# A change to a kernel

A Trainium2 kernel in Tile. Each change is traced through the code before it is run; then its result is given, and at the end why.

## The inputs

From the reference program:

~~~python
kernel_name = 'mk_seq_postln_d1_jaxref_r4_43dfb8'
~~~

The reference program's inputs, by name, type and shape:

~~~text
L0_attn_x: float32 [8, 1024, 256]
L0_attn_Wq: float32 [256, 1024]
L0_attn_bq: float32 [1024]
L0_attn_Wk: float32 [256, 1024]
L0_attn_bk: float32 [1024]
L0_attn_Wv: float32 [256, 1024]
L0_attn_bv: float32 [1024]
L0_attn_Wo: float32 [1024, 256]
L0_attn_bo: float32 [256]
L0_ffn_in_proj_w: float32 [768, 256]
L0_ffn_in_proj_b: float32 [768]
L0_ffn_out_proj_w: float32 [256, 256]
L0_ffn_out_proj_b: float32 [256]
L0_ffn_ln1_g: float32 [256]
L0_ffn_ln1_b: float32 [256]
L0_ffn_ln2_g: float32 [256]
L0_ffn_ln2_b: float32 [256]
L0_ffn_wg: float32 [256, 8]
L0_ffn_w1: float32 [8, 256, 1024]
L0_ffn_b1: float32 [8, 1024]
L0_ffn_w2: float32 [8, 1024, 256]
L0_ffn_b2: float32 [8, 256]
~~~

## The kernel

This version passes the check below. Parts that the changes do not touch are left out, as marked.

~~~python
from contextlib import ExitStack
import concourse.bass as bass
import concourse.tile as tile
from concourse import mybir
from concourse.masks import make_identity, make_upper_triangular
from concourse._compat import with_exitstack
FP = mybir.dt.float32
BF = mybir.dt.bfloat16
I32 = mybir.dt.int32
ET = mybir.EngineType
AF = mybir.ActivationFunctionType
ALU = mybir.AluOpType
AX = mybir.AxisListType
PSUM = bass.MemoryType.PSUM
P = 128
D = 256
DC = D // P
H1, C1 = 16, 64
HID = H1 * C1
L, N = 8, 1024
NT = L * N // P
NJ = N // P
# ... lines 23 to 25 left out
PB = P // L
HW2 = 64
RW = 2 * D + 1
EARLY = 2
# ... lines 30 to 32 left out
def fused_kernel(ctx: ExitStack, tc: tile.TileContext, a: dict, out: bass.AP):
    nc = tc.nc
    const = ctx.enter_context(tc.tile_pool(name="const", bufs=1))
    small = ctx.enter_context(tc.tile_pool(name="small", bufs=4))
    ident = const.tile([P, P], FP, name="ident")
    make_identity(nc, ident)
# ... lines 39 to 44 left out
    def norm_scalars(r, rs=None):
# ... lines 46 to 51 left out
        if rs is None:
# ... lines 53 to 55 left out
    both = ctx.enter_context(tc.tile_pool(name="both", bufs=1))
    share = {
        "wk": both.tile([P, DC, HID], FP, name="wk"),
        "wq": both.tile([P, DC, HID], FP, name="wq"),
        "wv": both.tile([P, DC, HID], FP, name="wv"),
        "bias": both.tile([P, 2, HID + 4 * E], FP, name="bias"),
        "V": both.tile([P, 2, H1, 4, 32], FP, name="V0"),
        "R": both.tile([P, 4, 8, C1], FP, name="R0"),
        "bqk": both.tile([P, 4], FP, name="bqk"),
        "in_b_v": both.tile([P, D + E], FP, name="row_in_b_v"),
        "wg": both.tile([P, DC, E], FP, name="wg"),
        "ww": both.tile([P, DC, 3, E], FP, name="ww"),
        "wrow": both.tile([P, 2, E], FP, name="wrow"),
        "mean": both.tile([P, E], FP, name="mean"),
        **{n: both.tile([P, DC], FP, name=f"col_{n}") for n in ("ln1_g", "ln1_b", "out_b")},
        "rep": both.tile([P, L, PB], BF, name="rep"),
        "other": both.tile([P, L, PB], BF, name="other"),
    }
    view = {
        "wi": share["wk"][:, :, : 3 * D + E],
        "x": [
            share["wq"].rearrange("p c (l d) -> p (c l) d", d=D),
            share["R"].rearrange("p c h i -> p (c h i)").rearrange("p (l d) -> p l d", d=D),
        ],
        "xT": share["wv"].rearrange("p c (b l n) -> p c b l n", l=L, n=PB),
        "qk": share["V"].rearrange("p j h u c -> p (j h u c)").rearrange("p (c w n) -> p c w n", c=DC, w=2),
# ... lines 82 to 85 left out
    V = matrix(share["V"], "j h u c")
    view["experts"] = [
        [matrix(share["wk"], "c f"), matrix(share["wq"], "c f")],
        [matrix(share["wv"], "c f"), matrix(share["bias"], "k f")[:, :FC, :]],
        [V[:, :FC, :], V[:, FC:, :]],
    ]
    phase_a(tc, a, ident, x1_d, norm_scalars, share, view)
# ... lines 93 to 102 left out
    phase_b(tc, a, ident, x1_d, rows_d, lg_d, keep, norm_scalars, share, view)
    phase_c(tc, a, ident, rows_d, keep, out, view)
# ... lines 105 to 123 left out
    nc.gpsimd.memset(new("quarter", [P, 1]), 0.25 * EPS)
def phase_a(tc, a, ident, x1_d, norm_scalars, share, view):
    nc = tc.nc
    G = 4
    NR = 4
    T0, TC = 352, 320
    own = slice(T0, T0 + TC)
    nb = TC // 32
    levels = {
        "A": [(16, 0, nb // 2)],
        "B": [(16, nb // 2, nb // 2)],
        "C": [(8, 0, 2 * nb)],
        "F": [(4, 0, 4 * nb), (2, 0, 8 * nb), (1, 0, 16 * nb), (0, 0, TC)],
    }
    both_heads = ((0, 0, 64, True), (1, 0, 64, True))
    last_heads = ((2, 0, 64, True), (3, 0, 64, True))
    whole = {0: both_heads, 1: last_heads, 2: tuple((h, 1, 32, True) for h in range(4))}
    plan = {
        0: whole,
        1: {0: both_heads, 2: ((0, 1, 32, True), (2, 0, 32, False), (3, 0, 32, False))},
        2: {
            1: ((2, 0, 32, False), (3, 0, 64, True)),
            2: ((0, 0, 32, False), (1, 0, 32, False), (2, 1, 32, True), (3, 1, 32, True)),
        },
        3: whole,
# ... lines 149 to 152 left out
    with (
        tc.tile_pool(name="aw", bufs=1) as wp,
        tc.tile_pool(name="ax", bufs=2) as xp,
        tc.tile_pool(name="aone", bufs=1) as op,
        tc.tile_pool(name="atok", bufs=2) as tp,
        tc.tile_pool(name="apair", bufs=3, space=PSUM) as pq,
        tc.tile_pool(name="aps", bufs=1, space=PSUM) as pps,
        tc.manual_schedule(),
    ):
# ... lines 162 to 180 left out
        for to, of, n in ((0, 0, 2), (2, 5, 3), (5, 2, 3)):
            nc.scalar.dma_start(bv[:, to : to + n], bv_c[:, of : of + n], allow_slow_non_contiguous=True)
# ... lines 183 to 193 left out
        )
        for u in range(4):
            r = slice(32 * u, 32 * u + 32)
            nc.vector.tensor_copy(sel[r], ident[r, None, r].to_broadcast([32, 4, 32]))
            nc.vector.tensor_copy(late[r], tri[r, r])
        HH = HID // 2
        lim = {}
        for n, big in (("hi", 3e38), ("lo", -3e38)):
            lim[n] = wp.tile([P, HH], BF, name=f"lim_{n}")
# ... lines 203 to 209 stand in the diff
        )
        nc.vector.tensor_scalar(minus, minus, odd, -1.0, ALU.mult, ALU.mult)
        NV = 2 * H1 - TC // C1
        Rs, Ls, Vs = [], [], []
        for i in range(2):
            Ls.append(wp.tile([P, 16, 4, 32], FP, name=f"L{i}"))
            R = wp.tile([P, 4, 8, C1], FP, name=f"R{i}") if i else share["R"]
            nc.gpsimd.memset(R, 0.0)
            Rs.append(R)
            V = wp.tile([P, NV, 4, 32], FP, name=f"V{i}") if i else share["V"].rearrange("p j h u c -> p (j h) u c")[:, :NV]
            nc.gpsimd.memset(V, 0.0)
            for aa in range(4):
                nc.gpsimd.memset(V[32 * aa : 32 * aa + 32, :, :, 8 * aa + 4 : 8 * aa + 5], 1.0)
            Vs.append(V)
        def preset(i):
            nc.vector.tensor_copy(Ls[i], minus[:, None, :, None].to_broadcast([P, 16, 4, 32]))
        preset(0)
        event = wp.tile([1, 1], FP, name="event")
        wait = mybir.DependencyInfo(mybir.DependencyClass.Sync, mybir.DependencyReason.DATA)
        nd = wp.tile([P, 2, HID], FP, name="nd")
        Ss = [wp.tile([P, 4, 2 * G, C1], FP, name=f"S{i}") for i in range(2)]
        nc.gpsimd.memset(Ss[0][:, :, 2 * G - 2 :, 0:32], 0.0)
        nc.gpsimd.memset(Ss[1][:, :, :3, 0:32], 0.0)
        part = {w: wp.tile([P, 2, TC // 2], FP, name=f"part{w}") for w in (16, 8, 4, 2, 1)}
# ... lines 234 to 239 stand in the diff
            k = state["k", t]
            cols = slice(half * 512, half * 512 + 512)
            ps = pps.tile([P, 512], FP, name="ps")
            for c in range(DC):
                nc.tensor.matmul(ps, xT_of[t][:, c, :], w["k"][:, c, cols], start=c == 0, stop=c == DC - 1)
            nc.vector.tensor_tensor(k[:, cols], ps, bias["k"][:, cols], ALU.add)
        def proj_v(t, half):
            if half == 0:
                state["vT", t] = op.tile([P, HID // P, P], FP, name="vT")
            vT = state["vT", t]
            ps = pps.tile([P, 512], FP, name="ps")
            for i in range(4):
                ch = 4 * half + i
# ... lines 253 to 260 left out
            nc.vector.tensor_tensor(
                vT[:, 4 * half : 4 * half + 4, :],
                ps.rearrange("p (i t) -> p i t", i=4),
                bv[:, 4 * half : 4 * half + 4, None].to_broadcast([P, 4, P]),
                ALU.add,
            )
        def spread_v(t, ww, half):
            src = state["vT", t].rearrange("p i (w u a b) -> p i w u a b", w=2, u=4, a=4)
            for qd in (2 * half, 2 * half + 1):
# ... lines 270 to 278 stand in the diff
            cols = slice(half * 512, half * 512 + 512)
            ps = pps.tile([P, 512], FP, name="ps")
            for c in range(DC):
                nc.tensor.matmul(ps, xT_of[t][:, c, :], w["q"][:, c, cols], start=c == 0, stop=c == DC - 1)
            nc.vector.scalar_tensor_tensor(
                qm[:, 0, cols], ps, C1**-0.5, bias["q"][:, cols], ALU.mult, ALU.add
            )
        def extrema(t, half):
            if half == 0:
                state["qm", t] = xp.tile([P, 2, HID], FP, name="qm")
            k = state["k", t]
            cols = slice(half * HH, half * HH + HH)
# ... lines 291 to 324 stand in the diff
        def gather(r):
            one = nc.gpsimd.memset(event, 0.0)
            for _, dma in state["moved"]:
                tc.add_manual_dep(one.ins, dma.ins.name, wait, reason="operands")
            state["ready", r % 2] = one, state["moved"]
        def scores(t, c, which):
            r = c // 2
            R, Lt = Rs[r % 2], Ls[r % 2]
            h0 = (c % 2) * G
            pair = [pq.tile([P, 2, 512], FP, name="pair") for _ in range(2)]
            bank = [pair[u // 2][:, u % 2, :] for u in range(4)]
            work = plan[c % 4][which]
            n = max(w[2] for w in work)
            starts, at = {}, 0
            for h, jb, m, mask in work:
                starts[h] = at
                at += 4 * m
            fill = [starts[w[0]] for w in work if w[3]]
            masked = [w[0] for w in work if w[3]]
            a0, a1 = fill[0], fill[-1] + 4 * n
            for h, jb, m, mask in sorted(work, key=lambda w: w[3]):
                if h == masked[0]:
                    for u in range(4):
                        pr = slice(32 * u, 32 * u + 32)
                        nc.tensor.matmul(
                            bank[u][:, a0:a1].rearrange("p (n i) -> p n i", i=n)[:, :, 0:32],
                            sel[pr].rearrange("p a j -> p (a j)"),
                            late[pr, None, :].to_broadcast([32, (a1 - a0) // n, 32]),
# ... lines 353 to 356 left out
                for u in range(4):
                    pr = slice(32 * u, 32 * u + 32)
                    one = nc.tensor.matmul(
                        bank[u][:, starts[h] : starts[h] + 4 * m].rearrange("p (b i) -> p b i", i=m),
                        Lt[pr, 2 * (h0 + h) + jb].rearrange("p a j -> p (a j)"),
                        R[pr, :, h0 + h, 64 - m :],
# ... lines 363 to 366 left out
                    ready, moved = state["ready", r % 2]
                    tc.add_manual_dep(one.ins, ready.ins.name, wait, reason="operands")
                    for part_, dma in moved:
                        if part_ is None or part_ == u:
                            tc.declare_no_dep(one.ins, dma.ins, reason="waited for by the event")
            es = spare.pop(0)
            for i in range(2):
                nc.scalar.activation(es[i][:, :, :at], pair[i][:, :, :at], AF.Exp)
            state["e", t, c, which] = es, starts
        def sums(t, c, which):
            ww, g = divmod(c, 4)
# ... lines 378 to 383 left out
            for h in heads:
# ... lines 385 to 389 left out
                spans.append((at, width))
                at += 4 * width
                for x, (k, (_, jb, n, _)) in enumerate(todo):
                    e, starts = state["e", t, c, k]
                    for u in range(4):
                        nc.tensor.matmul(
                            dst[32 * u : 32 * u + 32, :, width - n :],
                            Vs[ww][:, H1 * jb + v, u, :],
# ... lines 398 to 402 left out
            last = alone or which == 1 and g not in inner
            if not alone:
                spare.append(state.pop(("e", t, c, which))[0])
            if last:
                spare.append(state.pop(("e", t, c, 2))[0])
# ... lines 408 to 411 left out
            to = G * (g % 2) + heads[0]
            pieces = [(0, 2)] if spans[0][1] == spans[1][1] else [(0, 1), (1, 1)]
            for x, nh in pieces:
                start, width = spans[x]
                nc.scalar.copy(
                    S[:, :, to + x : to + x + nh, C1 - width :].rearrange("p b h i -> p h b i"),
# ... lines 418 to 421 left out
            if last and g % 2 == 1:
                state["back"] = ww, g
                if c != 1:
                    bring_back(t)
        def bring_back(t):
            ww, g = state["back"]
            S, h0 = Ss[g // 2], g * G
            tok = nd[64 * ww : 64 * ww + 64].rearrange("(x b) s f -> x b s f", b=4)
            Sx = S.rearrange("(x b) c h i -> x b c (h i)", b=8)
            cols = slice((h0 - G) * C1, (h0 + G) * C1)
            for b in range(4):
                nc.gpsimd.dma_start(tok[:, b, 0, cols], Sx[:, b, b, :])
            nc.gpsimd.dma_start(nd[64 * ww : 64 * ww + 64, 1, cols], Sx[:, 4])
        def token_v(t, ps):
            for i in range(2):
                nc.tensor.transpose(ps[:, (2 + i) * P : (3 + i) * P], state["vT", t][:, HID // P - 2 + i, :], ident)
            state["vt", t] = op.tile([P, TC], FP, name="vt")
            state["pv", t] = ps
        def token_v_more(t, ps, at):
            for x, (ch, r) in enumerate(((2, slice(96, 128)), (5, slice(0, 32)))):
                nc.tensor.matmul(
                    ps[:, at + 32 * x : at + 32 * x + 32],
                    state["vT", t][:, slot[ch], :],
                    ident[:, r],
# ... lines 446 to 448 left out
        def token_v_more_out(t, ps, at):
            for x in range(2):
                nc.scalar.copy(
                    state["vt", t][:, (TC - 32) * x : (TC - 32) * x + 32], ps[:, at + 32 * x : at + 32 * x + 32]
                )
        def token_v_out(t):
            nc.scalar.copy(state["vt", t][:, 32 : TC - 32], state["pv", t][:, 2 * P :])
        def token_row(row, level, second):
            w, b, nb = level
            if w:
                return row.rearrange("p (b z i) -> p b z i", z=2, i=w)[:, b : b + nb, second, :]
            return row
        def token_tiles(t, n):
            tiles = []
            flat, at = None, 0
            for w, b, nb in levels[n]:
                if w > 1:
                    if flat is None:
                        size = sum(x * x * y for x, _, y in levels[n] if x > 1)
                        flat = (tp if n != "F" else op).tile([P, size], FP, name="s" if n != "F" else "s4")
                    s = flat[:, at : at + nb * w * w].rearrange("p (b i j) -> p b i j", b=nb, i=w)
                    at += nb * w * w
                else:
                    s = part[w][:, 1, :]
                    s = s[:, :, None] if w else s
                tiles.append(s)
            state["s", t, n] = flat, tiles
        def token_scores(t, n):
            token_tiles(t, n)
            for level, s in zip(levels[n], state["s", t, n][1]):
                w = level[0]
                k, q = token_row(state["k", t][:, own], level, 0), token_row(state["qm", t][:, 0, own], level, 1)
# ... lines 481 to 487 stand in the diff
                m = token_row(state["qm", t][:, 1, own], level, 1)
# ... lines 489 to 496 stand in the diff
            for level, s in zip(levels[n], tiles):
# ... lines 498 to 512 stand in the diff
        def token_sums(t, n):
            for level, s in zip(levels[n], state["s", t, n][1]):
# ... lines 515 to 537 stand in the diff
            state["attT", t] = op.tile([P, HID // P, P], FP, name="attT")
            ps = pq.tile([P, 2, 512], FP, name="pair").rearrange("p a (c t) -> p (a c) t", t=P)
            for c in range(HID // P):
                nc.tensor.transpose(ps[:, c, :], state["att", t][:, c * P : (c + 1) * P], ident)
            nc.scalar.copy(state["attT", t], ps)
        def residual(t):
            xr = op.tile([P, D], FP, name="xr")
            nc.sync.dma_start(xr, x_d[:, t, :])
            state["xr", t] = xr
        def residual_bias(t):
# ... lines 548 to 561 left out
        def output(t, half):
            attT, ps = state["attT", t], state["po", t]
            for c in range(4 * half, 4 * half + 4):
# ... lines 565 to 567 left out
            if half == 1:
# ... lines 569 to 571 left out
        def normal(t):
# ... lines 573 to 590 left out
        def lead_mask():
# ... lines 592 to 594 left out
            for h in range(2):
                r = slice(h * HW2, h * HW2 + PB)
                nc.vector.tensor_copy(rep[r], ident[r, None, r].to_broadcast([PB, L, PB]))
# ... lines 598 to 600 left out
        def lead_logits():
            def column(n):
                return share[n][:, :, None].to_broadcast([P, DC, E])
            ww, wg, mean, wrow = (share[n] for n in ("ww", "wg", "mean", "wrow"))
            ones = share["wk"][:, 0, HID - P :]
            nc.vector.memset(ones, 1.0)
            w = ww[:, :, 0, :]
# ... lines 608 to 612 left out
            nc.vector.tensor_tensor(w, w, mean[:, None, :].to_broadcast([P, DC, E]), ALU.subtract)
            nc.vector.tensor_copy(view["wi"][:, :, 3 * D :], w)
            nc.vector.tensor_tensor(ww[:, :, 1, :], w, column("out_b"), ALU.mult)
            nc.vector.tensor_tensor(ww[:, :, 2, :], wg, column("ln1_b"), ALU.mult)
            for c in range(DC):
                nc.tensor.matmul(
                    ps[:, 1, : 2 * E],
                    ones,
                    ww[:, c, 1:, :].rearrange("p k e -> p (k e)"),
# ... lines 622 to 626 left out
        def lead_turn(k):
            ps = pq.tile([P, 2, 512], FP, name="pair")
            for i in range(4):
                for c in range(DC):
                    n = 2 * (i % 2) + c
                    nc.tensor.transpose(
                        ps[:, i // 2, n * P : (n + 1) * P], view["x"][0][:, 4 * k + i, c * P : (c + 1) * P], ident
# ... lines 634 to 639 left out
        def lead_qk(c, which):
# ... lines 641 to 643 left out
            for half in range(2):
                for d in range(DC):
                    nc.tensor.matmul(
                        ps[:, half, :],
                        view["wi"][:, d, ch * P : (ch + 1) * P],
                        xT[:, d, half * 512 : half * 512 + 512],
# ... lines 650 to 659 left out
        def lead_v(k):
# ... lines 661 to 671 left out
            nc.vector.tensor_tensor(
                view["v"][:, 2 * k : 2 * k + 2, :],
                ps[:, :, : D + E],
                share["in_b_v"][:, None, :].to_broadcast([P, 2, D + E]),
# ... lines 676 to 686 left out
                (lead_v, 0),
                (lead_v, 1),
                (lead_qk, 1, 0),
                (lead_qk, 1, 1),
                (lead_v, 2),
                (lead_v, 3),
            ],
        }
        between = {
# ... lines 696 to 727 stand in the diff
                return
            which, fn, *args = job
            tt = t + {"+": 1, "": 0, "-": -1, "--": -2, "all": 0}[which]
            if 0 <= tt < NT or which == "all":
                fn(tt, *args)
        proj_k(0, 0)
        extrema(0, 0)
        proj_q(0, 0)
        products(0, 0)
        maxima(0, 0)
# ... lines 738 to 742 left out
        proj_v(0, 1)
        spread_v(0, 0, 0)
        spread_v(0, 0, 1)
        token_v(0, pps.tile([P, 512], FP, name="ps"))
        token_v_more(0, state["pv", 0], 0)
        token_v_more_out(0, state["pv", 0], 0)
        token_v_out(0)
        preset(1)
        extrema(0, 1)
# ... lines 752 to 757 stand in the diff
            live, more = t < NT, t + 1 < NT
# ... lines 759 to 766 stand in the diff
                    gather((c + 1) // 2 % 4)
                if live and c % 2 == 0 and c < 6:
                    build(t, c // 2 + 1)
                elif c == 6 and more:
                    build(t + 1, 0)
                if before is not None:
                    sums(*before)
                    before = None
                if c == 6 and t + 2 < NT:
# ... lines 776 to 778 left out
                for job in fill_a.get(c, ()):
                    side(t, job)
                for fn, *args in lead.get((t, c), ()):
# ... lines 782 to 784 left out
                for job in middle.get(c, ()):
                    side(t, job)
                side(t, between.get(c))
# ... lines 788 to 794 left out
                for job in fill_b.get(c, ()):
                    side(t, job)
        normal(NT - 1)
# ... lines 798 to 800 left out
def phase_b(tc, a, ident, x1_d, rows_d, lg_d, keep, norm_scalars, share, view):
    nc = tc.nc
    HW = 64
    B = P // L
    NB = P // B
    with (
        tc.tile_pool(name="bw", bufs=1) as wp,
        tc.tile_pool(name="bgroup", bufs=2) as gp,
        tc.tile_pool(name="bx", bufs=1) as xp,
        tc.tile_pool(name="bwork", bufs=2) as kp,
        tc.tile_pool(name="bsc", bufs=2, space=PSUM) as p2,
        tc.tile_pool(name="bps", bufs=1, space=PSUM) as p1,
        tc.tile_pool(name="bfill", bufs=3, space=PSUM) as pf,
        tc.manual_schedule(),
    ):
        wi, bqk, rep, other = view["wi"], share["bqk"], share["rep"], share["other"]
        ww, wrow = share["ww"], share["wrow"]
        rows = {"in_b_v": share["in_b_v"]}
        for n in ("out_b", "ln1_g", "ln1_b", "ln2_b"):
            rows[n] = wp.tile([P, D + E], FP, name=f"row_{n}")
            nc.scalar.dma_start(rows[n][:, :D], a[n].partition_broadcast(P))
# ... lines 822 to 830 left out
        G = {("x", 0): view["x"][0], ("x", 1): view["x"][1], ("qk", 0): view["qk"], ("v", 0): view["v"]}
# ... lines 832 to 835 left out
        def beside():
            ps = pf.tile([P, 512], FP, name="fill")
            for k in range(DC):
                for c in range(DC):
                    nc.tensor.matmul(
                        ps[:, k * E : (k + 1) * E],
                        outw[:, c, k * P : (k + 1) * P],
                        ww[:, c, 0, :],
# ... lines 844 to 850 left out
        def turn_x(j, l0):
# ... lines 852 to 855 left out
            for l in range(2):
                for c in range(DC):
                    n = 2 * l + c
                    nc.tensor.transpose(
                        ps[:, n * P : (n + 1) * P], G["x", j][:, l0 + l, c * P : (c + 1) * P], ident
                    )
            for l, copy in enumerate((nc.vector.tensor_copy, nc.scalar.copy)):
                copy(
                    G["xT", j][:, :, :, l0 + l, :],
                    ps[:, l * D : (l + 1) * D].rearrange("p (c b n) -> p c b n", c=DC, n=B),
                )
        def project_qk(j, c, which, half):
            xT = G["xT", j].rearrange("p c b l n -> p c (b l n)")
            cols = slice(half * 512, half * 512 + 512)
            ch = which * DC + c
            ps = pf.tile([P, 512], FP, name="fill")
            for d in range(DC):
                nc.tensor.matmul(
                    ps, wi[:, d, ch * P : (ch + 1) * P], xT[:, d, cols], start=d == 0, stop=d == DC - 1
                )
            nc.scalar.activation(
                G["qk", j][:, c, which, cols],
# ... lines 878 to 882 left out
        def project_v(j, b):
# ... lines 884 to 891 left out
            nc.vector.tensor_tensor(G["v", j][:, b, :], ps[:, : D + E], rows["in_b_v"], ALU.add)
            if b == NB - 1:
                move_logits(j)
        def move_logits(j):
            for l in range(L):
                nc.sync.dma_start(
                    lg_d[j].rearrange("(b n) l e -> l n b e", n=B)[l],
                    G["v", j][l * B : (l + 1) * B, :, D:],
# ... lines 900 to 902 left out
        def scores(j, c, ib):
# ... lines 904 to 906 left out
            for h in range(2):
                nc.tensor.matmul(
                    sc[:, h, :].rearrange("p (b k) -> p b k", b=4),
                    rep[prs[h]].rearrange("p l n -> p (l n)"),
                    other[prs[h]].rearrange("p l n -> p (l n)")[:, None, :].to_broadcast([HW, 4, P]),
# ... lines 912 to 915 left out
            for b in range(4):
                cols = slice((4 * ib + b) * P, (4 * ib + b + 1) * P)
                for h in range(2):
                    nc.tensor.matmul(
                        sc[:, h, b * P : (b + 1) * P],
                        qk[prs[h], c, 0, cols],
                        qk[prs[h], c, 1, cols],
# ... lines 923 to 927 left out
            nc.vector.tensor_reduce(mx, sc.rearrange("p h (b k) -> p (h b) k", b=4), AX.X, ALU.max)
# ... lines 929 to 932 left out
        def weights(state, half):
            sc, mx, s, sm = state
            for g in range(4 * half, 4 * half + 4):
                nc.scalar.activation(
                    s[:, g, :],
                    sc[:, g // 4, (g % 4) * P : (g % 4 + 1) * P],
                    AF.Exp,
# ... lines 940 to 942 left out
        def normed(state):
            sc, mx, s, sm = state
            nc.vector.reciprocal(sm, sm)
            nc.vector.tensor_tensor(s, s, sm[:, :, None].to_broadcast([P, 8, P]), ALU.mult)
        def turn_s(state):
            pt, s = state[0], state[2]
            for g in range(8):
                nc.tensor.transpose(pt[:, g // 4, (g % 4) * P : (g % 4 + 1) * P], s[:, g, :], ident)
# ... lines 951 to 953 left out
        def weighted(j, c, ib, sT):
# ... lines 955 to 968 left out
            nc.scalar.copy(
                G["oT", j][:, c, :, 64 * ib : 64 * ib + 64].rearrange("p l (b n) -> p b l n", n=B),
                ps.rearrange("p (b l n) -> p b l n", b=4, n=B),
            )
        def residual(j, l0):
            xb = kp.tile([P, 2, D], FP, name="xb")
            nc.gpsimd.tensor_tensor(
                xb, G["x", j][:, l0 : l0 + 2, :], rows["out_b"][:, None, :D].to_broadcast([P, 2, D]), ALU.add
            )
            G["xb", j, l0] = xb
        def output(j, l):
# ... lines 980 to 993 left out
            scalars.append(norm_scalars(r, G["rs", j][:, l : l + 1]))
        def normal(j, l0):
# ... lines 996 to 998 left out
            for l in range(2):
                mean, rs = sc[l]
                nc.vector.scalar_tensor_tensor(
                    y[:, l, :], r[:, l, :], mean, rows["ln1_g"][:, :D], ALU.subtract, ALU.mult
                )
                nc.vector.scalar_tensor_tensor(
                    y[:, l, :], y[:, l, :], rs, rows["ln1_b"][:, :D], ALU.mult, ALU.add
                )
            nc.gpsimd.tensor_tensor(
                yx[:, :, D:],
                G["x", j][:, l0 : l0 + 2, :],
                rows["ln2_b"][:, None, :D].to_broadcast([P, 2, D]),
# ... lines 1011 to 1013 left out
        def over_experts(v):
            return v[:, :, None].to_broadcast([P, L, E])
        def exps(j):
            lg = G["lg", j]
            nc.vector.tensor_tensor(lg, lg, over_experts(G["rs", j]), ALU.mult)
            nc.vector.tensor_tensor(lg, lg, wrow[:, None, 1, :].to_broadcast([P, L, E]), ALU.add)
            top = kp.tile([P, L], FP, name="top")
            nc.vector.tensor_reduce(top, lg, AX.X, ALU.max)
            nc.vector.tensor_tensor(lg, lg, over_experts(top), ALU.subtract)
            nc.scalar.activation(lg, lg, AF.Exp)
        def choice(j):
            lg = G["lg", j]
            total = kp.tile([P, L], FP, name="total")
            nc.vector.tensor_reduce(total, lg, AX.X, ALU.add)
            nc.vector.reciprocal(total, total)
            nc.vector.tensor_tensor(lg, lg, over_experts(total), ALU.mult)
            gate = kp.tile([P, L, 1], FP, name="gate")
            nc.vector.tensor_reduce(gate[:, :, 0], lg, AX.X, ALU.max)
            nc.sync.dma_start(rows_v[j][:, :, 2 * D :], gate, allow_slow_non_contiguous=True)
            rank = keep["rank"][:, None, :].to_broadcast([P, L, E])
            nc.vector.tensor_tensor(lg, lg, over_experts(gate[:, :, 0]), ALU.is_equal)
            nc.vector.tensor_tensor(lg, lg, rank, ALU.mult)
            nc.vector.tensor_reduce(red_v[:, j], lg, AX.X, ALU.max)
            nc.vector.tensor_tensor(hot_v[:, j], rank, over_experts(red_v[:, j]), ALU.is_equal)
        def load_expert(e, piece, w1=True):
            f0 = piece * 2 * P
            G["we", e, piece] = []
            for n in ("w1", "w2") if w1 else ("w2",):
                w = kp.tile([P, 2, D], FP, name=n)
                src = a["w1T" if n == "w1" else n][e, f0 : f0 + 2 * P, :]
                nc.sync.dma_start(w, src.rearrange("(c p) d -> p c d", p=P))
                G["we", e, piece].append(w)
# ... lines 1046 to 1073 left out
        def fills(j):
# ... lines 1075 to 1078 left out
            X = 0 <= j < E - EARLY
            def put(part, ok, fn, *args):
                if ok:
                    o[part].append((fn, *args))
            last = j == NJ
# ... lines 1084 to 1093 left out
            put(0, X, expert_bias, EARLY + j, 0)
            put(0, N, project_qk, nxt, 0, 0, 0)
            put(0, O, normal, prv, 0)
# ... lines 1097 to 1102 left out
            put(1, O, normal, prv, 2)
            put(1, O, output, prv, 4)
            put(1, X, expert_bias, EARLY + j, 1)
# ... lines 1106 to 1110 left out
            put(2, O, normal, prv, 4)
# ... lines 1112 to 1114 left out
            put(2, X, expert_bias, EARLY + j, 2)
# ... lines 1116 to 1118 left out
            put(2, O and not last, normal, prv, 6)
# ... lines 1120 to 1123 left out
            put(3, X, expert_bias, EARLY + j, 3)
            put(3, N, project_qk, nxt, 1, 1, 0)
            put(3, O, choice, prv)
            put(3, last, normal, prv, 6)
# ... lines 1128 to 1134 left out
        before = None
        for j in range(NJ + 1):
            parts = fills(j)
            for n in range(4):
                work = list(parts[n])
                def some(k):
                    for _ in range(k):
                        if work and not (n == 0 and before and work[0][0] is output):
                            fn, *args = work.pop(0)
                            fn(*args)
                live = 0 <= j < NJ
                e = {(NJ - 1, 1): EARLY, (NJ - 1, 2): EARLY + 2, (NJ, 0): EARLY + 1}.get((j, n))
                if e is not None:
                    for w, name in zip(view["experts"][e % 3], ("w1T", "w2")):
# ... lines 1149 to 1174 left out
def phase_c(tc, a, ident, rows_d, keep, out, view):
    nc = tc.nc
    ST = CAP // P
    Q = 4
    NQ = NT // Q
    with (
        tc.tile_pool(name="cone", bufs=1) as op,
        tc.tile_pool(name="cwork", bufs=4) as kp,
        tc.tile_pool(name="crow", bufs=6) as gp,
        tc.tile_pool(name="cnorm", bufs=3) as np_,
        tc.tile_pool(name="cp", bufs=3, space=PSUM) as pp,
        tc.tile_pool(name="cw", bufs=1, space=PSUM) as pw,
        tc.tile_pool(name="cq", bufs=4, space=PSUM) as pq,
        tc.manual_schedule(),
    ):
        hot, red, first, place = keep["hot"], keep["red"], keep["first"], keep["place"]
        flat = hot.rearrange("p e t -> p (e t)")
# ... lines 1192 to 1196 left out
        wait = mybir.DependencyInfo(mybir.DependencyClass.Sync, mybir.DependencyReason.DATA)
        def load(e, halves=(0, 1), behind=None):
            if 0 in halves:
                ex[e] = view["experts"][e % 3]
            for h in halves:
                fs = slice(h * FC // 2, (h + 1) * FC // 2)
                for w, n in zip(ex[e], ("w1T", "w2")):
                    one = nc.sync.dma_start(w[:, fs, :], a[n][e].rearrange("(c p) d -> p c d", p=P)[:, fs, :])
                    if behind is not None:
                        tc.add_manual_dep(one.ins, behind.ins.name, wait, reason="transfers in turn with the rows")
# ... lines 1207 to 1235 left out
        nc.tensor.matmul(p_in, keep["before"], flat, start=True, stop=True)
# ... lines 1237 to 1252 left out
        nc.tensor.matmul(p_over[:, :NT], keep["before"], over, start=True, stop=True)
# ... lines 1254 to 1300 left out
        K, KD = 8, 2
        p_tok = pq.tile([P, 512], FP, name="pr")
        column = keep["column"]
        for k in range(NT // K):
# ... lines 1305 to 1319 left out
            both = np_.tile([P, K, 2, NT], BF, name="both")
# ... lines 1321 to 1359 left out
        def turned(q, pair):
            g = st["g", q]
            pt = pp.tile([P, 512], FP, name="ps")
            for i in range(2):
                for c in range(DC):
                    n = 2 * i + c
                    last = nc.tensor.transpose(
# ... lines 1367 to 1395 left out
        def spread(q, k, i, row):
            turn = q + 1 + k
            if turn not in moments:
                moments[turn] = kp.tile([P, 2, Q, 2], FP, name="mv"), set()
# ... lines 1400 to 1441 left out
        def normed(k, q):
            src, dst = st["zn"[k], q], np_.tile([P, Q, D], FP, name="no"[k])
# ... lines 1444 to 1455 left out
        def scatter(q, i):
# ... lines 1457 to 1459 left out
            one = nc.gpsimd.indirect_dma_start(
# ... lines 1461 to 1539 left out
~~~

## The check

Each version is built for the chip and then run in the instruction-level simulator with its race detector on. The run must end, and the outputs must be finite and agree with the reference within bounds. A version can fail by a data race, a semaphore race, a deadlock, NaN or inf, wrong values, a read of memory that it has not written, or a refusal by the build. The simulator fills memory that was never written with NaN and refuses most reads of bytes that still belong to an earlier tile. Tile gives a tile its slot at its first write; tiles of one tag take their slots in the order in which the code first writes them, while other ready work may be reordered; a deadlock over slots is found when the kernel is built. The race detector takes semaphore waits and drains, with what follows from them, as order. Queue order serves between TensorE's matmuls and transposes, except in the row-tile case below; on another engine it does not order a compute instruction's write after an earlier compute instruction's read, whatever the distance. It also counts as data races, when nothing orders them, two engines on one PSUM bank and 32-partition quadrant, reads included; two matmuls from different row tiles of one tiling mode into one bank and quadrant; and two Pool instructions in which different Q7 cores both read or both write the same 16 partitions, the cores being counted from each operand's start partition. A wait on an engine's compute instruction covers its earlier compute instructions. Most reads of SBUF or PSUM bytes last written under another tensor's name are refused, padding included.

## Change 1, to the kernel above

~~~diff
--- before.py
+++ after.py
@@ -203,7 +203,7 @@
             nc.vector.memset(lim[n], big)
             nc.vector.memset(lim[n].rearrange("p (h c) -> p h c", c=C1)[:, :, 0:1], -big)
         odd = wp.tile([P, 1], FP, name="odd")
-        nc.vector.tensor_reduce(odd, ident.rearrange("p (t s) -> p s t", s=2)[:, 1, :], AX.X, ALU.add)
+        nc.vector.tensor_reduce(odd, ident.rearrange("p (t s b) -> p s t b", s=2, b=4)[:, 1], AX.XY, ALU.add)
         minus = wp.tile([P, 4], FP, name="minus")
         nc.vector.tensor_reduce(
             minus, ident.rearrange("p (u a e) -> p a u e", u=4, a=4), AX.XY, ALU.add
@@ -234,6 +234,10 @@
         corner = share["V"].rearrange("p j h u c -> p (j h u c)")[:, NV * P :].rearrange("p (s f) -> p s f", s=2)
         part[0] = corner
         state = {}
+        def shared(one):
+            state["last"] = one
+        def behind(one):
+            tc.add_manual_dep(one.ins, state["last"].ins.name, wait, reason="shared port")
         def proj_k(t, half):
             if half == 0:
                 state["k", t] = xp.tile([P, HID], FP, name="k")
@@ -270,9 +274,11 @@
                 r, at, n = qd // 2, H1 * (qd % 2), 8 - qd % 2 * (2 + qd // 2)
                 V = Vs[ww][:, at + r : at + r + 2 * n - 1 : 2].rearrange("p i u (a b) -> p i u a b", a=4)
                 for aa in range(4):
-                    nc.vector.tensor_copy(
-                        V[32 * aa : 32 * aa + 32, :, :, aa, 0:4],
-                        src[32 * qd : 32 * qd + 32, :n, ww, :, aa, :],
+                    shared(
+                        nc.vector.tensor_copy(
+                            V[32 * aa : 32 * aa + 32, :, :, aa, 0:4],
+                            src[32 * qd : 32 * qd + 32, :n, ww, :, aa, :],
+                        )
                     )
         def proj_q(t, half):
             qm = state["qm", t]
@@ -291,34 +297,33 @@
             hi = state["qm", t][:, 1, cols]
             nc.vector.tensor_tensor_scan(hi, lim["hi"], k[:, cols], 0.0, ALU.min, ALU.max)
             lo = op.tile([P, HH], FP, name="lo")
-            state["scan", t, half] = nc.vector.tensor_tensor_scan(lo, lim["lo"], k[:, cols], 0.0, ALU.max, ALU.min)
+            shared(nc.vector.tensor_tensor_scan(lo, lim["lo"], k[:, cols], 0.0, ALU.max, ALU.min))
             state["lo", t, half] = lo
         def products(t, half):
             qm = state["qm", t]
             cols = slice(half * HH, half * HH + HH)
             hi, lo = qm[:, 1, cols], state["lo", t, half]
-            nc.gpsimd.tensor_tensor(hi, hi, qm[:, 0, cols], ALU.mult)
+            behind(nc.gpsimd.tensor_tensor(hi, hi, qm[:, 0, cols], ALU.mult))
             nc.gpsimd.tensor_tensor(lo, lo, qm[:, 0, cols], ALU.mult)
         def maxima(t, half):
             hi, lo = state["qm", t][:, 1, half * HH : half * HH + HH], state["lo", t, half]
-            nc.vector.tensor_tensor(hi, hi, lo, ALU.max)
+            shared(nc.vector.tensor_tensor(hi, hi, lo, ALU.max))
         def build(t, r):
             ww, g = divmod(r, 2)
             cols = slice(g * 512, g * 512 + 512)
             tok = slice(64 * ww, 64 * ww + 64)
-            R = Rs[r % 2].rearrange("(x b s) c h i -> x b s c (h i)", b=4, s=2)
+            R = Rs[r % 2].rearrange("(y b) c h i -> y b c (h i)", b=4)
             q = state["qm", t][tok].rearrange("(x b) s f -> x b s f", b=4)
             moved = []
             for b in range(4):
-                for s in range(2):
-                    moved.append((None, nc.gpsimd.dma_start(R[:, b, s, b, :], q[:, b, s, cols])))
-            Lt = Ls[r % 2].rearrange("(u a b s) g c j -> u a b s g c j", u=4, a=4, b=4)
+                moved.append((None, nc.gpsimd.dma_start(R[:, b, b, :], q[:, b, :, cols])))
+            Lt = Ls[r % 2].rearrange("(u a s b) g c j -> u a s b g c j", u=4, a=4, s=2)
             k = state["k", t][tok].rearrange("(u a b) (g j) -> u a b g j", u=4, a=4, j=32)
             for u in range(4):
                 for aa in range(4):
-                    queue = nc.scalar if t + r == 0 and aa % 2 else nc.sync
+                    queue = nc.scalar if t + r == 0 and aa % 2 else nc.gpsimd if u == 3 and aa > 1 else nc.sync
                     one = queue.dma_start(
-                        Lt[u, aa, :, 0, :, aa, :], k[u, aa, :, 16 * g : 16 * g + 16, :]
+                        Lt[u, aa, 0, :, :, aa, :], k[u, aa, :, 16 * g : 16 * g + 16, :]
                     )
                     moved.append((u, one))
             state["moved"] = moved
@@ -481,7 +486,7 @@
                 if w > 1:
                     shape = [P, level[2], w, w]
                     k, q = k[:, :, None, :].to_broadcast(shape), q[:, :, :, None].to_broadcast(shape)
-                nc.vector.tensor_tensor(s, k, q, ALU.mult)
+                shared(nc.vector.tensor_tensor(s, k, q, ALU.mult))
         def token_less(t, n):
             for level, s in zip(levels[n], state["s", t, n][1]):
                 w = level[0]
@@ -489,8 +494,8 @@
                 if w > 1:
                     m = m[:, :, :, None].to_broadcast([P, level[2], w, w])
                 one = nc.gpsimd.tensor_tensor(s, s, m, ALU.subtract)
-                if n == "A" and t + 1 < NT:
-                    tc.add_manual_dep(one.ins, state["scan", t + 1, 0].ins.name, wait, reason="behind the scans")
+                if level is levels[n][0]:
+                    behind(one)
         def token_exp(t, n):
             flat, tiles = state["s", t, n]
             nc.scalar.activation(flat, flat, AF.Exp)
@@ -498,15 +503,19 @@
                 if level[0] < 2:
                     nc.scalar.activation(s, s, AF.Exp)
         def token_weigh(t, n):
-            for level, s in zip(levels[n], state["s", t, n][1]):
+            work = list(zip(levels[n], state["s", t, n][1]))
+            for level, s in work:
+                if level[0] > 1:
+                    nc.vector.tensor_reduce(token_place(level, 1), s, AX.X, ALU.add)
+            for level, s in work:
                 w, b, nb = level
                 v = token_row(state["vt", t], level, 0)
-                if w < 2:
+                if w > 1:
+                    to, v = s, v[:, :, None, :].to_broadcast([P, nb, w, w])
+                else:
                     num = part[w][:, 0, :]
-                    nc.vector.tensor_tensor(num[:, :, None] if w else num, s, v, ALU.mult)
-                    continue
-                nc.vector.tensor_reduce(token_place(level, 1), s, AX.X, ALU.add)
-                nc.vector.tensor_tensor(s, s, v[:, :, None, :].to_broadcast([P, nb, w, w]), ALU.mult)
+                    to = num[:, :, None] if w else num
+                shared(nc.vector.tensor_tensor(to, s, v, ALU.mult))
         def token_place(level, z):
             w, b, nb = level
             return part[w][:, z, :].rearrange("p (b i) -> p b i", i=w)[:, b : b + nb, :]
@@ -515,23 +524,24 @@
                 if level[0] > 1:
                     nc.vector.tensor_reduce(token_place(level, 0), s, AX.X, ALU.add)
         columns = (slice(0, T0), own, slice(T0 + TC, HID))
+        def complete(t):
+            both = nd[:, :, own]
+            nc.vector.tensor_tensor(both, both, corner, ALU.add)
+            for w, p in part.items():
+                if w == 0:
+                    continue
+                rows = both.rearrange("p s (b z i) -> p s b z i", z=2, i=w)[:, :, :, 1, :]
+                shared(
+                    nc.vector.tensor_tensor(rows, rows, p.rearrange("p s (b i) -> p s b i", i=w), ALU.add)
+                )
         def invert(t, n):
             if n == 0:
                 state["att", t] = op.tile([P, HID], FP, name="att")
-            att = state["att", t]
             cols = columns[n]
-            if n == 1:
-                both = nd[:, :, own]
-                nc.vector.tensor_tensor(both, both, corner, ALU.add)
-                for w, p in part.items():
-                    if w == 0:
-                        continue
-                    rows = both.rearrange("p s (b z i) -> p s b z i", z=2, i=w)[:, :, :, 1, :]
-                    nc.vector.tensor_tensor(rows, rows, p.rearrange("p s (b i) -> p s b i", i=w), ALU.add)
-            nc.vector.reciprocal(att[:, cols], nd[:, 1, cols])
+            nc.vector.reciprocal(state["att", t][:, cols], nd[:, 1, cols])
         def divide(t, n):
             att, cols = state["att", t], columns[n]
-            nc.vector.tensor_tensor(att[:, cols], att[:, cols], nd[:, 0, cols], ALU.mult)
+            shared(nc.vector.tensor_tensor(att[:, cols], att[:, cols], nd[:, 0, cols], ALU.mult))
         def store(t):
             nc.sync.dma_start(x1_d[t * P : (t + 1) * P, :], state["x1o", t])
         def turn(t):
@@ -696,32 +706,34 @@
             0: ("+", proj_k, 0), 1: ("+", proj_k, 1), 2: ("+", proj_q, 0), 3: ("+", proj_q, 1),
             4: ("+", proj_v, 0), 5: ("+", proj_v, 1), 6: ("all", output_v), 7: ("all", output_o),
         }
-        head = {
-            1: [("", token_less, "A"), ("", token_less, "B")],
-        }
         fill_a = {
             0: [("", spread_v, 1, 0), ("", spread_v, 1, 1)],
-            1: [("-", invert, 2), ("-", token_sums, "F")],
             2: [("-", residual)],
-            3: [("", bring_back), ("+", products, 0)],
-            5: [("", token_less, "C"), ("+", products, 1), ("-", residual_bias)],
-            6: [("--", normal), ("+", maxima, 1)],
+            3: [("", bring_back)],
+            5: [("-", residual_bias)],
+            6: [("", token_sums, "B"), ("+", token_scores, "A")],
         }
         middle = {
-            1: [("", token_exp, "A")],
-            2: [("", token_exp, "B")],
-            4: [("", token_exp, "F")],
+            0: [("", token_exp, "A")],
+            2: [("", token_exp, "F")],
+            4: [("", token_exp, "B")],
             6: [("", token_exp, "C")],
         }
         fill_b = {
-            0: [("+", extrema, 0)],
-            1: [("-", invert, 1), ("-", divide, 1)],
-            2: [("", token_scores, "F"), ("", token_less, "F"), ("", token_weigh, "A"), ("", token_weigh, "B")],
-            3: [("", token_sums, "A"), ("", token_sums, "B"), ("", token_scores, "C"), ("-", divide, 2)],
-            4: [("-", turn), ("+", maxima, 0), ("+", extrema, 1), ("", token_weigh, "F")],
-            5: [("+", spread_v, 0, 0), ("+", spread_v, 0, 1)],
-            6: [("", token_weigh, "C")],
-            7: [("", token_sums, "C"), ("+", token_scores, "A"), ("", invert, 0), ("+", token_scores, "B"), ("", divide, 0)],
+            0: [("", token_less, "F"), ("-", invert, 0), ("-", invert, 2), ("+", extrema, 0)],
+            1: [("-", complete), ("", token_weigh, "A")],
+            2: [
+                ("+", products, 0), ("", token_less, "B"),
+                ("-", invert, 1), ("", token_sums, "A"), ("-", divide, 0), ("-", divide, 1), ("-", divide, 2),
+            ],
+            3: [("", token_scores, "C"), ("+", maxima, 0), ("+", extrema, 1), ("", token_weigh, "F")],
+            4: [
+                ("-", turn), ("+", products, 1), ("", token_less, "C"),
+                ("", token_sums, "F"), ("", token_weigh, "B"),
+            ],
+            5: [("+", spread_v, 0, 0), ("+", spread_v, 0, 1), ("+", maxima, 1), ("--", normal)],
+            6: [("", token_weigh, "C"), ("+", token_less, "A"), ("", token_sums, "C"), ("+", token_scores, "F")],
+            7: [("+", token_scores, "B")],
         }
         def side(t, job):
             if job is None:
@@ -752,6 +764,8 @@
         products(0, 1)
         maxima(0, 1)
         token_scores(0, "A")
+        token_less(0, "A")
+        token_scores(0, "F")
         token_scores(0, "B")
         before = None
         for t in range(NT + 1):
@@ -759,8 +773,6 @@
             for c in range(8):
                 mixed = c % 4 in inner
                 first = inner[c % 4][0] == 0 if mixed else 0
-                for job in head.get(c, ()):
-                    side(t, job)
                 if live:
                     scores(t, c, 2)
                 if c % 2 == 1 and (live and c < 7 or more):
~~~

### Trace

**Step 1. The hunks in order.**
- `odd`: the sum now selects bit 2 of the partition number (`t s b`, b=4), where it was bit 0.
- `shared`/`behind`: `state["last"]` keeps a Vector instruction, and `behind` adds a Sync edge from a Pool instruction to it.
- `spread_v`, `extrema`, `maxima`, `token_scores`: wrapped by `shared`. `products`: its first op goes `behind`.
- `build`: R and Lt partitions are regrouped from `(.. b s)` to `(.. s b)`. There are four R DMAs instead of eight, and two Lt DMAs move to the gpsimd queue.
- `token_less`: the first level of each n goes `behind`.
- `token_weigh`: all reduces first, then the multiplies.
- `complete`: taken out of `invert(t, 1)`, touching `nd`, `corner` and `part`.
- Schedule tables: `head` is removed and most token jobs move. `token_scores(+, "F")` is now in `fill_b[6]`, and `complete(-)` in `fill_b[1]`.
- Prologue: `token_less(0,"A")` and `token_scores(0,"F")` are added. The loop over `head` is gone.

**Step 2. `odd`.** `ident` is [P,128]. `"p (t s b) -> p s t b"` gives [P,2,16,4], and `[:, 1]` leaves [P,16,4]. The XY sum is 1 exactly where partition bit 2 is set. `minus` keeps u=4, a=4, e=8, so -1 lands on rows 8a+4..8a+7 of each 32. Does that match the new Lt? `(u a s b)` puts row = 32u+8a+4s+b, so s=1 is bit 2. It does.

**Step 3. `build`, R.** `R[:, b, b, :]` is partitions 4y+b, y 0..31, shape [32,512]. The source `q[:, b, :, cols]` is [16,2,512] in order x, s, f. With y=2x+s the row is 8x+4s+b. For x=5, s=1, b=2 the row is 46: u=1, a=1, s=1, b=2, token 4·5+2=22. Lt for u=1, a=1, b=2 reads token 16+4+2=22. They agree. Both sides keep partitions in dim 0 of their own pattern: the source steps s along the row, and the destination steps 4 rows in dim 0. The counts are 16384 each. `bring_back` pairs [64,512] with [16,4,512], so unequal shapes are accepted.

The memset zeros survive, because rows with p mod 4 = b are written only at c=b. The contraction gives k·q − m per (a, b), as before.

**Step 4. Queues and the event.** `gather` adds edges from its Pool memset to every entry of `moved`, whichever queue issued it. For t+r=0, odd aa stays on scalar, and u=3, aa=2 goes to gpsimd. The DMA page says a completion semaphore orders landed data whichever engine issued it. Closed by `tc.add_manual_dep(one.ins, dma.ins.name, wait, ...)`.

**Step 5. `behind`.** Is `state["last"]` set before its first use? `extrema(0, 0)` precedes `products(0, 0)`. Each recorded instruction is traced before the Pool op that waits on it, so no edge points forward and no cycle comes from it.

**Step 6. The rings.** Tag `s`, two slots. At the start of tile t, A(t) and B(t) are live.
- `token_sums A` in `fill_b[2]` frees one, and `token_scores C` in `fill_b[3]` takes it.
- `token_sums B` in `fill_a[6]` precedes A(t+1) in the same list.
- `token_sums C` in `fill_b[6]` precedes B(t+1) in `fill_b[7]`.

`s4`, one slot: `token_sums F` in `fill_b[4]` precedes F(t+1) in `fill_b[6]`. `lo`, one slot: `maxima 0` precedes `extrema 1` in `fill_b[3]`. No slot wait goes backward.

**Step 7. Operands of the moved jobs.** `proj_k(+,0)` in `between[0]` precedes `extrema(+,0)` in `fill_b[0]`. `proj_q(+,0)` in `between[2]` precedes `products(+,0)`. `proj_q(+,1)` in `between[3]` precedes `products(+,1)` in `fill_b[4]`. `maxima(+,0)` comes at 3, before `build(t+1, 0)` at 6. `maxima(+,1)` comes at 5, before `build(t+1,1)`. `token_less A` in `fill_b[6]` follows both maxima. These hold.

**Step 8. `nd`.** Do the inverts and divides of t−1 finish before `nd` is rewritten? The next rewrite is `bring_back` in `fill_a[3]`, and all divides are in `fill_b[2]`. It is safe.

**Step 9. The tiles of level F that are not in a ring.** `token_tiles` takes `s = part[w][:, 1, :]` for w = 1 and w = 0. Those are single buffers: `part[1]` and `part[0] = corner`. Who reads them last for tile t? `complete(t)`, through `tensor_tensor(both, both, corner, ALU.add)` and the loop over `part.items()`. It runs as `("-", complete)` in `fill_b[1]` of trip t+1.

By hand, for t=0:
- Trip 0, c=2: `token_exp F` leaves exp values in `corner[:,1]` and `part[1][:,1]`.
- Trip 0, c=3: `token_weigh F` writes `[:,0]`.
- Trip 0, c=6, `fill_b[6]`: `token_scores(1, "F")` writes k·q of tile 1 over `corner[:,1]` and `part[1][:,1]`.
- Trip 1, c=0: `token_less(1, "F")` subtracts m.
- Trip 1, c=1: `complete(0)` adds these into `nd[:, 1, own]` of tile 0.

So numerators belong to tile 0 and denominators to tile 1, before their exponential. The old table scored F in `fill_b[2]`, after `invert(-,1)` in `fill_b[1]`. Tile's tracked edges follow the traced order, so this is ordered and not a race. The same happens for every tile but the last, where `side` drops tt=NT.

**Step 10. Merely wrong, or not finite?** Take column 384, the first of head 6. `plan[1][2]` has `(2, 0, 32, False)`, which covers only queries 32..63. `Ss[0][:, :, 2*G-2:, 0:32]` is zeroed, so `nd[:,1,384]` comes back 0. Column 384 is offset 32 in `own`, which is in the z=0 half at each of w=16, 8, 4, 2, 1. Only `corner` adds there.

At a head start `lim` is −big for hi and +big for lo, so both scans give k exactly. m = max(q·k, q·k), and raw k·q − m is exactly 0. The denominator is 0 + 0, `nc.vector.reciprocal` gives inf, and `divide` multiplies it by the numerator v: inf, or NaN for v=0. The attention transpose and projection then carry it to the whole row.

**Step 11. The rest.** The `token_weigh` reordering reads `s` in the reduce before it is overwritten by the multiply, which is right. `normal(--)` moves slightly earlier than the old place relative to `output_o` in `between[7]` of an earlier trip. Its body is left out.

**Step 12. Weighing.** The regrouping of partitions, the rings and the added edges all close. The overwritten `part[1]` and `corner` denominators are certain on every schedule. Through the exact zero at a head start they should first show as inf or NaN. Finite wrong values are the alternative, if the two products were to round differently.

Verdict before the run: it produces NaN or inf (chance of passing: 4 in 100).

### Result

The version produced NaN or inf.

~~~text
NonfiniteError: att_1281 has 640 nonfinite elements, 1.5625%
~~~

## Trying a fix

Steps 9 and 10 found it. The 640 nonfinite `att` elements fit 128 rows times the five head starts inside `own` (384 to 640), 1 in 64 of its 40960. Scoring F must come after `complete` of the previous tile, which itself cannot precede the last `bring_back`.

~~~diff
--- before.py
+++ after.py
@@ -721,6 +721,6 @@
         }
         fill_b = {
-            0: [("", token_less, "F"), ("-", invert, 0), ("-", invert, 2), ("+", extrema, 0)],
-            1: [("-", complete), ("", token_weigh, "A")],
+            0: [("-", invert, 0), ("-", invert, 2), ("+", extrema, 0)],
+            1: [("-", complete), ("", token_scores, "F"), ("", token_less, "F"), ("", token_weigh, "A")],
             2: [
                 ("+", products, 0), ("", token_less, "B"),
@@ -733,5 +733,5 @@
             ],
             5: [("+", spread_v, 0, 0), ("+", spread_v, 0, 1), ("+", maxima, 1), ("--", normal)],
-            6: [("", token_weigh, "C"), ("+", token_less, "A"), ("", token_sums, "C"), ("+", token_scores, "F")],
+            6: [("", token_weigh, "C"), ("+", token_less, "A"), ("", token_sums, "C")],
             7: [("+", token_scores, "B")],
         }
@@ -766,5 +766,4 @@
         token_scores(0, "A")
         token_less(0, "A")
-        token_scores(0, "F")
         token_scores(0, "B")
         before = None
~~~

With the patch `complete` of tile t-1 reads `corner` and `part[1]` before tile t scores over them, and scoring and subtraction still precede `token_exp` F in `middle[2]`. Operands k and qm of tile t live past this point, since level C reads them later. The `s4` slot is freed by `token_sums` F in the trip before, and no tile grows. What remains is a second fault in the other moved jobs or left-out lines; none shows in the printed order. Chance of passing: 85 in 100.

The patched version passed the check.

The pass bears out the cause, and the patch cures the fault: `complete` of the earlier tile now reads `corner` and `part[1]` before the next scoring. It was not run on a chip. It gives up scoring F a tile ahead, also at w=4 and w=2, whose scores lie in `s4` and did not need to move. Separate buffers for the raw w=1 and w=0 scores, from which `token_exp` writes into `part` after `complete`, would be another way if room for them can be found in SBUF (not run). No run tested a hunk alone.

## Why change 1 failed

A buffer allocated once for all tiles may take the next tile's data only after its last reader for the current tile. The rule binds here because `token_tiles` puts the w=1 and w=0 scores into `part` and takes no fresh tile for them. Before the change, F was scored after the previous tile's `invert(-,1)`, in the same trip. A chip would be harmed (not run): the overwrite is in the ordered program, so the denominators are wrong there as well.

The trace in hindsight. The verdict before the run was right. Step 9 decided it, by asking who last reads the `part` buffers that no ring protects; step 10 showed that the overwritten denominator is an exact zero at a head start if the two products round alike. Step 10 worked only column 384; the other four head starts follow from the same `False` entries in `plan` and the zeroed parts of `Ss`. The result bears on the doubt left in step 12: a count that fits all five head starts on every row means that the two products rounded alike. Step 11 left the move of `normal` open, since its body is left out; the patched version, which keeps that move, passed.

To carry over. When a job of a software pipeline is moved past jobs of another iteration, check each buffer it writes or reads that is allocated once rather than per tile, and see that the buffer's last reader for the earlier iteration still comes before the first write for the later one; ring counts do not cover it.
